# A change to a kernel

A Trainium2 kernel in raw Bass. Each change is traced through the code before it is run; then its result is given, and at the end why.

## The inputs

From the reference program:

~~~python
kernel_name = 'mk_sandwich_d1_jaxref_r8_e04fa8'
_drawn_inputs = setup_inputs
def setup_inputs(seed: int=0):
    np.random.seed(seed)
    _w = jnp.asarray
    def _L0_attn_setup():
        import jax, jax.numpy as jnp
        import numpy as np
        DIM = 256
        HIDDEN = 256
        HEADS = 4
        HD = HIDDEN // HEADS
        EPS = 1e-06
        BATCH = 4
        SEQ = 256
        key = jax.random.key(seed)
        k0, k1, k2, k3 = jax.random.split(key, 4)
        s = 0.02
        x = jax.random.normal(k0, (BATCH, SEQ, DIM), dtype=jnp.float32)
        W_in = jax.random.normal(k1, (HIDDEN, DIM), dtype=jnp.float32) * s
        W_gate = jax.random.normal(k2, (4 * HIDDEN, HIDDEN), dtype=jnp.float32) * s
        b_gate = jnp.zeros((4 * HIDDEN,), dtype=jnp.float32)
        rms_w = jnp.ones((HD,), dtype=jnp.float32)
        W_out = jax.random.normal(k3, (DIM, HIDDEN), dtype=jnp.float32) * s
        return {'x': x, 'W_in': W_in, 'W_gate': W_gate, 'b_gate': b_gate, 'rms_w': rms_w, 'W_out': W_out}
    _L0_attn_in = _L0_attn_setup()
    def _L0_ffn_setup():
        import jax, jax.numpy as jnp
        import numpy as np
        ALPHA = 1.702
        LIMIT = 7.0
        TOP_K = 4
        B, S, H = (1, 128, 256)
        E, D = (16, 256)
        key = jax.random.key(seed)
        ks = jax.random.split(key, 7)
        s = 0.02
        return {'hidden_states': jax.random.normal(ks[0], (B, S, H), dtype=jnp.float32), 'router_weight': jax.random.normal(ks[1], (E, H), dtype=jnp.float32) * s, 'router_bias': jax.random.normal(ks[2], (E,), dtype=jnp.float32) * s, 'gate_up_proj': jax.random.normal(ks[3], (E, H, 2 * D), dtype=jnp.float32) * s, 'gate_up_proj_bias': jax.random.normal(ks[4], (E, 2 * D), dtype=jnp.float32) * s, 'down_proj': jax.random.normal(ks[5], (E, D, H), dtype=jnp.float32) * s, 'down_proj_bias': jax.random.normal(ks[6], (E, H), dtype=jnp.float32) * s}
    _L0_ffn_in = _L0_ffn_setup()
    _d = {'L0_attn_x': _L0_attn_in['x'], 'L0_attn_W_in': _L0_attn_in['W_in'], 'L0_attn_W_gate': _L0_attn_in['W_gate'], 'L0_attn_b_gate': _L0_attn_in['b_gate'], 'L0_attn_rms_w': _L0_attn_in['rms_w'], 'L0_attn_W_out': _L0_attn_in['W_out'], 'L0_ffn_router_weight': _L0_ffn_in['router_weight'], 'L0_ffn_router_bias': _L0_ffn_in['router_bias'], 'L0_ffn_gate_up_proj': _L0_ffn_in['gate_up_proj'], 'L0_ffn_gate_up_proj_bias': _L0_ffn_in['gate_up_proj_bias'], 'L0_ffn_down_proj': _L0_ffn_in['down_proj'], 'L0_ffn_down_proj_bias': _L0_ffn_in['down_proj_bias']}
    _x0 = _d['L0_attn_x']
    _d['L0_attn_x'] = jax.random.normal(jax.random.fold_in(jax.random.key(seed), 1), (16, 256, 256), dtype=_x0.dtype)
    del _x0
    return _d
def setup_inputs(seed=0):
    import zlib
    import numpy as np
    out = dict(_drawn_inputs(seed))
    spreads = {'L0_attn_b_gate': (0.0, 0.1), 'L0_attn_rms_w': (1.0, 0.2)}
    factors = {}
    for name, (base, spread) in spreads.items():
        noise = np.random.default_rng([zlib.crc32(name.encode()), seed]).standard_normal(out[name].shape)
        drawn = base * np.exp(spread * noise) if base else spread * noise
        out[name] = jnp.asarray(drawn.astype(out[name].dtype))
    for name, factor in factors.items():
        out[name] = (out[name] * factor).astype(out[name].dtype)
    return out
~~~

## The kernel

This version passes the check below. Parts that the changes do not touch are left out, as marked.

~~~python
import concourse.bass as bass
from concourse import mybir
from contextlib import ExitStack
import math
import numpy as np
P = 128
BATCH, SEQ, DIM = 16, 256, 256
TOKENS = BATCH * SEQ
HEADS, HD = 4, 64
PAIRS = 2
KT = DIM // P
BLK = 512
BT = BLK // P
NBLK = TOKENS // BLK
NTILE = TOKENS // P
GATES = 4 * DIM
CHUNKS = GATES // P
E, TOPK, FF = 16, 4, 256
ROW = DIM + 2 * E
# ... lines 20 to 34 stand in the diff
COUNT_AT = 1
LATE = TILES - EARLY
SPARE = TILES - ZROWS // P
LIMIT, ALPHA = 7.0, 1.702
GLU_TOP = LIMIT * (1.0 + math.tanh(LIMIT * ALPHA / 2))
# ... lines 40 to 46 stand in the diff
GU0 = PARTS_DN + 1
SLOTS = PARTS + 2
XRING = 5
CONV_DN = ((1, 4), (1, 6), (2, 2), (2, 4), (2, 6), (3, 2), (3, 4), (3, 6))
CONV_GU = ((4, 4), (4, 6), (5, 2), (5, 4), (5, 6), (6, 2), (6, 4), (6, 6), (7, 2), (7, 4), (7, 6),
           (8, 0), (8, 2), (8, 4), (8, 5), (8, 6))
SQUARE_AT = (((0, 4),) * 2 + ((0, 5),) * 2 + ((0, 6),) * 2 + ((0, 7),) * 2
             + ((1, 2), (1, 3), (1, 3), (1, 5), (1, 5), (1, 7), (1, 7))
             + ((2, 0),) + ((2, 4),) * 3 + ((2, 5),) + ((3, 0),) + ((3, 4),) * 3)
X_BITS, A_BITS = 11, 9
C_IDENT, C_HALF, C_IOTA, C_BASE, C_DEST, C_SEL = 0, 128, 130, 146, 162, 178
C_PAD = C_SEL + 8 * P
C_SPARE = C_PAD + 2 * E
C_LEN = C_SPARE + 2 * SPARE
DUMP0 = TOKENS
B_TRI, B_ONE = 0, 128
B_LEN = 256
# ... lines 64 to 82 left out
class Link:
    def __init__(self, eng, sem):
        self.eng, self.sem, self.n = eng, sem, 0
# ... lines 86 to 91 left out
    def send(self, ins):
        ins.then_inc(self.sem, 1)
        self.n += 1
        return self.n
    def wait(self, count):
        self.eng.wait_ge(self.sem, count)
def build(nc, x, w_in, w_gate, b_gate, rms_w, w_out, w_router, b_router, w_gu, b_gu, w_dn, b_dn,
# ... lines 99 to 104 left out
    ds = bass.ds
    ctx = ExitStack()
    with ctx:
        def sb(name, shape, dt=f32):
            return ctx.enter_context(nc.sbuf_tensor(name, shape, dt))
        def sem(name):
            return ctx.enter_context(nc.semaphore(name))
# ... lines 112 to 116 left out
        sums = [nc.dram_tensor(f"sums{a}", [TOKENS + (E + SPARE) * P, DIM], f32, kind="Internal").ap() for a in range(SUMS)]
        X = sb("X", [P, XRING * BT, DIM])
        W = sb("W", [P, SLOTS * PART])
# ... lines 120 to 122 left out
        x2_own = sb("x2_own", [P, PART])
# ... lines 124 to 131 left out
        PS = ctx.enter_context(nc.psum_tensor("PS", [P, 8, 512], f32))
        W16 = W[:, :].bitcast(f16)
        KBf = W[:, 0:B_LEN]
# ... lines 135 to 137 left out
        at = [0]
        def cut(n, parts=P):
            lo = at[0]
            at[0] += n
            assert at[0] <= ARENA
            return arena[0:parts, lo:lo + n]
        WcT = cut(KT * GATES).rearrange("p (k g) -> p k g", k=KT)
        xn = cut(BT * DIM).rearrange("p (j d) -> p j d", j=BT)
        xT = cut(KT * BLK).rearrange("p (k t) -> p k t", k=KT)
        g_i, g_c, g_f = [cut(PART).rearrange("p (k t) -> p k t", k=PAIRS) for _ in range(3)]
        cell = cut(PART).rearrange("p (k t) -> p k t", k=PAIRS)
        stage = at[0]
        g_o = [cut(PART).rearrange("p (k t) -> p k t", k=PAIRS) for _ in range(2)]
        csq = cut(PART).rearrange("p (k t) -> p k t", k=PAIRS)
        cn = hT = csq
        yn_flat = cut(PART)
        yn = yn_flat.rearrange("p (j d) -> p j d", j=BT)
        x2T = yn_flat.rearrange("p (k t) -> p k t", k=KT)
        WoT = cut(PAIRS * DIM).rearrange("p (k g) -> p k g", k=PAIRS)
        WrT = cut(KT * E).rearrange("p (k g) -> p k g", k=KT)
        rows_flat = [cut(BT * ROW) for _ in range(2)]
        rows = [r.rearrange("p (j d) -> p j d", j=BT) for r in rows_flat]
        rows16 = [r.bitcast(f16) for r in rows]
        WgT = arena[:, stage:stage + KT * GATES].rearrange("p (k g) -> p k g", k=KT)
        WiT = arena[:, stage + KT * GATES:stage + KT * GATES + KT * DIM].rearrange("p (k g) -> p k g", k=KT)
        brow, nrow = [r[0:E, 0:2 * FF] for r in rows_flat]
        x2 = x2_own[:, :].rearrange("p (j d) -> p j d", j=BT)
        junk = W16[:, GU0 * 2 * PART:GU0 * 2 * PART + PART].bitcast(bf16)
        at[0] = 0
        xrow = [cut(DIM).bitcast(f16) for _ in range(UN)]
        xq = [cut(DIM).bitcast(f16).rearrange("p (k t) -> p k t", k=2 * KT) for _ in range(NX)]
        meta = [cut(2) for _ in range(MU)]
        identY = cut(P)
        xT16 = PS[:, 3, 0:DIM].bitcast(f16)
        ah, al = [[cut(DIM // 2).bitcast(f16).rearrange("p (k t) -> p k t", k=KT) for _ in range(2)]
# ... lines 173 to 184 stand in the diff
            sat[0] += n
            assert sat[0] <= 1024
            v = small[0:parts, lo:lo + n]
            return v if dt == f32 else v.bitcast(dt)
        bG = tiny(CHUNKS)
        rmsw = tiny(1)
        r_sub = tiny(E)
        mv1 = tiny(NTILE * 2).rearrange("p (j s) -> p j s", s=2)
        r1 = tiny(NTILE)
        nv, na, nb_, ny = tiny(NTILE), tiny(NTILE), tiny(NTILE), tiny(NTILE)
        st2 = tiny(BT * 6).rearrange("p (j s) -> p j s", s=6)
        mv2 = tiny(BT * 2).rearrange("p (j s) -> p j s", s=2)
        mv3 = tiny(BT * 2).rearrange("p (j s) -> p j s", s=2)
        mr1 = tiny(NTILE)
        rs = tiny(BT + BT * HEADS + BT)
        r2, mr2, mr3 = tiny(BT), tiny(BT), tiny(BT)
        rT = tiny(P, parts=BT * HEADS)
# ... lines 202 to 210 left out
        r4, mr4 = [[tiny(2 * BT) for _ in range(2)] for _ in range(2)]
        slotf = tiny(BT * TOPK).rearrange("p (j s) -> p j s", s=TOPK)
        slot = [tiny(BT * TOPK, i32) for _ in range(2)]
# ... lines 214 to 218 left out
        ssq = tiny(PARTS)
        peak, peak_all, expo = tiny(1), tiny(1), tiny(1, i32)
        w_scale = [tiny(1), tiny(1)]
        gu_one, gu_inv, act_scale, y_inv = tiny(1), tiny(1), tiny(1), tiny(1)
        gu_hi, gu_lo, glu_hi, tanh_scale = tiny(1), tiny(1), tiny(1), tiny(1)
        oh = sb("oh", [P, BT, TOPK, E])
        prod = sb("prod", [P, BT, TOPK, E])
        spread = prod[:, 0:2, :, :].rearrange("p j k e -> p (j k e)")
        ident16 = sb("ident16", [P, P], f16)
        slot_e = sb("slot_e", [P, BT, E])
        chosen = sb("chosen", [P, BT, E], bf16)
        before = sb("before", [P, E], bf16)
        mstep = sb("mstep", [P, E])
        passed = prod[:, 0, 0, :]
        e_base = spread[0:1, :]
        nth = K[:, C_DEST:C_DEST + 1]
        s_const, s_w, s_gate, s_bdn = sem("s_const"), sem("s_w"), sem("s_gate"), sem("s_bdn")
# ... lines 236 to 242 stand in the diff
        hi_ready, lo_ready, one_ready = sem("hi_ready"), sem("lo_ready"), sem("one_ready")
        wc_mm, wc_copy, half_b, kb_ready = sem("wc_mm"), sem("wc_copy"), sem("half_b"), sem("kb_ready")
        xn_ready, xT_mm, xT_ready = sem("xn_ready"), sem("xT_mm"), sem("xT_ready")
        gate_mm, gate_act, f_ready = sem("gate_mm"), sem("gate_act"), sem("f_ready")
        u_ready = sem("u_ready")
        cell_ready, csq_ready, ms_mm = sem("cell_ready"), sem("csq_ready"), sem("ms_mm")
        rms_ready, rT_mm, rT_ready, rb_mm = sem("rms_ready"), sem("rT_mm"), sem("rT_ready"), sem("rb_mm")
        cn_ready, tanh_ready, h_ready = sem("cn_ready"), sem("tanh_ready"), sem("h_ready")
        y_mm, r2_ready, yn_ready = sem("y_mm"), sem("r2_ready"), sem("yn_ready")
        r1_ready, r3_ready = sem("r1_ready"), sem("r3_ready")
        x2_ready, x2T_mm, x2T_ready = sem("x2_ready"), sem("x2T_mm"), sem("x2T_ready")
        log_mm, wdiff, wexp_ready = sem("log_mm"), sem("wdiff"), sem("wexp_ready")
        chosen_ready, rank_mm, before_ready = sem("chosen_ready"), sem("rank_mm"), sem("before_ready")
        slot_ready = sem("slot_ready")
        rows_sent = [sem(f"rows_sent{b}") for b in range(2)]
        rows_free = sem("rows_free")
        v_link = sem("v_link")
        cnt_mm, cols_ready = sem("cnt_mm"), sem("cols_ready")
        tab_mm, tab_ready, pad_sent = sem("tab_mm"), sem("tab_ready"), sem("pad_sent")
# ... lines 262 to 275 stand in the diff
        out_sent = sem("out_sent")
        block = ctx.enter_context(nc.Block())
        x_v = x.rearrange("(n p) d -> p n d", p=P)
        out_v = out.rearrange("(n p) d -> p n d", p=P)
        def steps(step):
            for s in range(NBLK + 2):
                step(s)
        def block_x(b):
            return X[:, BT * (b % XRING):BT * (b % XRING + 1), :]
        def order(n):
            return PARTS_GU + n if n < PARTS_DN else n - PARTS_DN
        def place(c):
            return c - PARTS_GU if c >= PARTS_GU else GU0 + c
        def held(table, top, eng, first, n):
            _, values = nc.values_load_multi_w_load_instructions(
                table[0:1, ds(first, n)], engines=[eng], min_val=0, max_val=top,
                skip_runtime_bounds_check_because="the table holds counts, capped at the last spare tile")
            return values
        def part(j):
            return (0, j, EARLY - j) if j < EARLY else (1, j - EARLY, TILES - j)
        def acc_bank(j):
            return j % 2 if j < EARLY else (j - EARLY + 2) % 3
        def tiles(step, eng=None, name=None):
            known = []
            for j in range(TILES + D_LAG):
                if name and j + 2 >= len(known) and len(known) < TILES:
                    h, at, left = part(len(known))
                    if at == 0:
                        eng.wait_ge(tab_ready, h + 1)
                    known += held(tab_e[h], E - 1, name, at, min(HELD, left))
                if name:
                    step(j, known[j] if j < TILES else None, known[j - D_LAG] if j >= D_LAG else None)
                else:
                    step(j)
        def source(c):
            return W[:, (place(c) + 1) * PART:(place(c) + 2) * PART]
        def halves(c):
            both = W16[:, place(c) * 2 * PART:(place(c) + 1) * 2 * PART].rearrange(
                "p (e h x) -> p h e x", e=2 if c >= PARTS_GU else 1, h=2)
            return both[:, 0, :, :], both[:, 1, :, :]
        def on(s0, lag):
            return 0 <= s0 - lag < NBLK
        @block.sync
        def _(sp):
            sp.sem_inc(rows_free, 2)
# ... lines 321 to 327 stand in the diff
            sp.dma_start(K[:, :], cst).then_inc(s_const, 16)
            load_x(1)
            sp.dma_start(KBf, cstb).then_inc(s_const, 16)
            sp.dma_start(WoT, w_out).then_inc(s_w, 16)
            sp.dma_start(WrT[:, 0, :], w_router[:, 0, :]).then_inc(s_w, 16)
            sp.dma_start(WrT[0:P - 1, 1, :], w_router[0:P - 1, 1, :]).then_inc(s_w, 16)
            sp.dma_start(WrT[P - 1:P, 1, :], b_router[P - 1:P, :]).then_inc(s_w, 16)
            sp.dma_start(bG, b_gate).then_inc(s_w, 16)
            sp.dma_start(rmsw, rms_w).then_inc(s_w, 16)
            sp.dma_start(brow, b_gu).then_inc(s_w, 16)
            sp.dma_start(nrow, last_rows.rearrange("o e x -> (o e) x")).then_inc(nrow_in, 16)
            sp.dma_start(r_sub, w_router[P - 1:P, KT - 1, :].to_broadcast([P, E])).then_inc(s_w, 16)
            for b in range(2, XRING):
                load_x(b)
            for c in range(0, PARTS_DN, 2):
                sp.dma_start(W[:, (c + 1) * PART:(c + 3) * PART], w_dn[:, c * PART:(c + 2) * PART]).then_inc(s_down, 16)
            for c in range(0, PARTS_GU, 2):
                sp.dma_start(W[:, (GU0 + 1 + c) * PART:(GU0 + 3 + c) * PART],
                             w_gu[:, c * PART:(c + 2) * PART]).then_inc(s_moe[c // 2], 16)
# ... lines 347 to 351 left out
            def store_x1(t):
                sp.wait_ge(r3_ready, t + 1)
                sp.dma_start(out_v[:, BT * t:BT * (t + 1), :], block_x(t)).then_inc(x1_sent, 16)
# ... lines 355 to 362 left out
            sp.dma_start(W[P - 1:P, (GU0 + 1) * PART:(GU0 + 1 + PARTS_GU) * PART]
                         .rearrange("o (e k x) -> o e k x", e=E, k=KT)[:, :, KT - 1, :],
                         bias_mem.rearrange("(o e) x -> o e x", o=1)).then_inc(bias_in, 16)
            for b in range(XRING + 1, NBLK):
                ring_x(b)
            sp.wait_ge(zero_ready, 1)
            for a in range(SUMS):
                sp.dma_start(sums[a][0:TOKENS, :].rearrange("(n p) d -> p n d", p=P),
# ... lines 371 to 374 left out
            for t in range(NBLK - XRING, NBLK):
                store_x1(t)
            def pads():
                pad = K[:, C_PAD - DIM:C_SPARE]
                first = held(tab_pad, E * REGION - P, mybir.EngineType.SP, 0, E)
                for e in range(E):
                    sp.dma_start(routed[ds(first[e], P), :], pad).then_inc(pad_sent, 16)
                sp.wait_ge(pad_sent, 16 * (E + 2))
            sp.wait_ge(gate_mm, NBLK * CHUNKS)
            rows_at, pairs_at = [], []
            for j in range(TILES):
                h, at, left = part(j)
                if at == 0:
                    sp.wait_ge(tab_ready, h + 1)
                    if h:
                        pads()
                    for lane in range(2):
                        sp.wait_ge(rows_sent[lane], 16 * (BT * TOPK // 2) * (NBLK if h else EARLY_AT + 1))
                if len(rows_at) == j:
                    top = PAD0 + (SPARE - 1) * P
                    rows_at += held(tab_row[h], top, mybir.EngineType.SP, at, min(HELD, left))
                    pairs_at += held(tab_m[h], top * (ROW // 2) + DIM // 2 + E - 1, mybir.EngineType.SP, at, min(HELD, left))
                u = j % UN
                if j >= UN:
# ... lines 399 to 410 stand in the diff
        def _(pe):
            mm = nc.tensor.matmul
            pe.wait_ge(s_gate, 16 * 2)
            for n in range(2):
                for m in range(KT):
                    for k in range(KT):
                        last = mm(PS[:, 2 * n + m, :], WiT[:, k, m * P:(m + 1) * P],
                                  WgT[:, k, n * 512:(n + 1) * 512], start=(k == 0), stop=(k == KT - 1))
                    last.then_inc(wc_mm, 1)
            def keep_busy(count, bank):
                for _ in range(count):
                    mm(PS[:, bank, 0:B_LEN], triB, KB[:, :], start=True, stop=True)
            def transposes_x(t):
                pe.wait_ge(xn_ready, t + 1)
                for k in range(KT):
                    for j in range(BT):
                        last = nc.tensor.transpose(PS[:, k, j * P:(j + 1) * P], xn[:, j, k * P:(k + 1) * P], ident)
# ... lines 428 to 510 left out
            def step(s):
                new, mid, old = on(s, 0), on(s, 1), on(s, 2)
                for c in range(CHUNKS):
                    if (s, c) == (NBLK, 2):
# ... lines 515 to 543 left out
            pe.wait_ge(low_done, PARTS)
            def row_transposes(j):
                pe.wait_ge(x_in[j % UN], 16 * (j // UN + 1))
                if j >= 1:
                    pe.wait_ge(xq_ready, j)
                for k in range(2 * KT):
                    last = nc.tensor.transpose(xT16[:, k * P:(k + 1) * P], xrow[j % UN][:, k * P:(k + 1) * P], ident16[:, :])
                last.then_inc(x_mm, 1)
            def gate_up(j, e):
# ... lines 553 to 556 left out
                w = W16[:, ds(e * (2 * PART) + GU0 * 2 * PART, 2 * PART)]
                for k in range(KT):
                    hi, lo = [w[:, h * PART + k * 2 * FF:h * PART + (k + 1) * 2 * FF] for h in range(2)]
# ... lines 560 to 569 left out
            def down(j, e):
# ... lines 571 to 574 left out
                w = W16[:, ds(e * PART, PART)]
                for k in range(KT):
                    hi, lo = [w[:, h * PART // 2 + k * DIM:h * PART // 2 + (k + 1) * DIM] for h in range(2)]
# ... lines 578 to 581 left out
            def tile_step(j, new, old):
                if j + 1 < TILES:
                    row_transposes(j + 1)
                if 0 <= j - A_LAG < TILES:
# ... lines 586 to 588 left out
                if j < TILES:
                    gate_up(j, new)
                if j == COUNT_AT:
                    pe.wait_ge(before_ready, NBLK + 1)
# ... lines 593 to 604 left out
            def biases(g):
                pe.wait_ge(sT_ready, g + 1)
                if g >= 3:
                    pe.wait_ge(t_ready, g - 2)
                for u in range(BT):
                    last = mm(PS[:, 2 * (g % 3) + u // 2, (u % 2) * DIM:(u % 2 + 1) * DIM],
                              sT[g][:, u * P:(u + 1) * P], Bdn[:, :], start=True, stop=True)
                last.then_inc(bias_mm, 1)
            pe.wait_ge(y2_ready, TILES + 2)
# ... lines 614 to 616 left out
            for g in range(NBLK):
                biases(g)
                if g + 2 < NBLK:
                    transpose_weights(g + 2)
        @block.scalar
        def _(act):
# ... lines 623 to 647 left out
            def norm_x(t):
                for j in range(BT):
                    n = slice(BT * t + j, BT * t + j + 1)
                    last = nc.scalar.activation(xn[:, j, :], block_x(t)[:, j, :], ACT.Identity,
                                                bias=mr1[:, n], scale=r1[:, n])
                last.then_inc(xn_ready, 1)
            def norm_x1(t):
                act.wait_ge(r3_ready, t + 1)
                if t:
                    act.wait_ge(lo_ready, t)
                for j in range(BT):
                    last = nc.scalar.activation(x2[:, j, 0:DIM - 1], block_x(t)[:, j, 0:DIM - 1],
                                                ACT.Identity, bias=mr3[:, j:j + 1], scale=rs[:, j:j + 1])
                last.then_inc(x2_ready, 1)
            def row_high(t):
# ... lines 663 to 665 left out
                act.wait_ge(rows_free, t + 1)
# ... lines 667 to 693 left out
            def squares(n):
                c = order(n)
                if c == PARTS_GU:
                    act.wait_ge(s_down, 16 * PARTS_DN // 2)
# ... lines 698 to 701 left out
            def high(n):
# ... lines 703 to 705 left out
                if n == PARTS_DN:
                    act.wait_ge(scale_ready, 2)
                    act.wait_ge(bias_in, 16)
                if n:
                    act.wait_ge(low_done, n)
# ... lines 711 to 713 left out
            def weight_work(s, c):
                for n, at in enumerate(SQUARE_AT):
                    if at == (s, c):
                        squares(n)
                for n, at in enumerate(CONV_DN + CONV_GU):
                    if at == (s, c):
# ... lines 720 to 748 left out
            act.wait_ge(r1_ready, 1)
            norm_x(0)
            evac_x(0)
            act.wait_ge(half_b, 1)
            steps(step)
            def evac_row(j):
                act.wait_ge(x_mm, j + 1)
                if j >= NX:
                    act.wait_ge(gu_mm, j + 1 - NX)
                copy(xq[j % NX].rearrange("p k t -> p (k t)"), xT16).then_inc(xq_ready, 1)
            def tile_step(j):
                if j + 1 < TILES:
                    evac_row(j + 1)
                if 0 <= j - A_LAG < TILES:
                    t = j - A_LAG
                    act.wait_ge(aT_mm, t + 1)
                    copy(ah[t % 2], PS[:, 4 + t % 2, 0:FF].rearrange("p (k t) -> p k t", k=KT),
# ... lines 766 to 775 stand in the diff
                    act.wait_ge(gu_mm, j + 1)
                    nc.scalar.activation(sg[j % NB], PS[:, acc_bank(j), 0:FF], ACT.Tanh, scale=tanh_scale).then_inc(sg_ready, 1)
            evac_row(0)
            tiles(tile_step)
            def evac_weights(g):
                act.wait_ge(sT_mm, g + 1)
                copy(sT[g], PS[0:E, 6 + g % 2, :]).then_inc(sT_ready, 1)
            def norm_z(g):
                act.wait_ge(rz_ready, g // 2 + 1)
                n, m = (g // 2) % 2, (g % 2) * BT
                for u in range(BT):
                    last = nc.scalar.activation(z[g][:, u, :], z[g][:, u, :], ACT.Identity,
                                                bias=mr4[n][:, m + u:m + u + 1], scale=r4[n][:, m + u:m + u + 1])
                last.then_inc(yz_ready, 1)
            for g in range(4):
                evac_weights(g)
            for g in range(NBLK):
                norm_z(g)
                if g + 4 < NBLK:
                    evac_weights(g + 4)
        @block.gpsimd
        def _(pool):
            def wait(s, n):
                pool.wait_ge(s, n)
                if not isinstance(n, int):
                    pool.nop(nofuse=True)
            def scatter(t):
                b = t % 2
                per = BT * TOPK // 2
                pool.wait_ge(slot_ready, t + 1)
                pool.wait_ge(lo_ready, t + 1)
                for jk in range(BT * TOPK):
                    lane = jk % 2
# ... lines 809 to 817 stand in the diff
                    pool.wait_ge(s_moe[e // 2], 16)
                    pool.wait_ge(squared, 2 + PARTS_DN + e + 1)
                pool.dma_start(W[:, (GU0 + 1 + e) * PART:(GU0 + 2 + e) * PART].rearrange("p (k x) -> p k x", k=KT),
                               neg_mem[e:e + 1, :].unsqueeze(1).to_broadcast([P, KT, 2 * FF]),
                               accum_op=ALU.add).then_inc(minus_done, 16)
# ... lines 823 to 836 stand in the diff
                pool.wait_ge(yz_ready, g + 1)
                pool.dma_start(out_v[:, BT * g:BT * (g + 1), :], z[g], accum_op=ALU.add).then_inc(out_sent, 16)
        @block.vector
        def _(dve):
            v = nc.vector
            L = Link(dve, v_link)
            def newton(w, o, last=None):
                a, b, y, s = na[:, 0:w], nb_[:, 0:w], ny[:, 0:w], nv[:, 0:w]
                L(v.tensor_scalar(a.bitcast(i32), s.bitcast(i32), 1, None, ALU.logical_shift_right))
                L(v.tensor_scalar(y.bitcast(i32), a.bitcast(i32), -1.0, MAGIC, ALU.mult, ALU.add))
                for n in range(3):
                    L(v.tensor_tensor(a, y, y, ALU.mult))
                    L(v.scalar_tensor_tensor(b, a, -0.5, s, ALU.mult, ALU.mult))
                    (last if last and n == 2 else L)(
                        v.scalar_tensor_tensor(y if n < 2 else o, b, 1.5, y, ALU.add, ALU.mult))
            v.memset(zero[:, :], 0.0).then_inc(zero_ready, 1)
            v.memset(before[:, :], 0.0).then_inc(before_ready, 1)
            v.memset(x2[:, :, DIM - 1:DIM], 1.0).then_inc(one_ready, 1)
            def stats_x(b):
                for j in range(BT):
                    last = v.bn_stats(st2[:, j, :], block_x(b)[:, j, :])
                L(last, True)
                for j in range(BT):
                    last = v.bn_aggr(mv1[:, BT * b + j, :], st2[:, j, :])
                L(last)
            def norms_x(lo, hi):
                L(v.tensor_scalar(nv[:, 0:hi - lo], mv1[:, lo:hi, 1], LN_EPS, None, ALU.add))
# ... lines 864 to 870 stand in the diff
            v.tensor_scalar(bG[:, 4:8], bG[:, 4:8], 0.5, None, ALU.mult).then_inc(half_b, 1)
            v.tensor_tensor(WrT[:, 0, :], WrT[:, 0, :], r_sub, ALU.subtract).then_inc(wr_ready, 1)
            v.tensor_tensor(WrT[0:P - 1, 1, :], WrT[0:P - 1, 1, :], r_sub[0:P - 1, :], ALU.subtract).then_inc(wr_ready, 1)
            v.tensor_scalar(brow[:, FF:2 * FF], brow[:, FF:2 * FF], 1.0, None, ALU.add).then_inc(brow_ready, 1)
            dve.wait_ge(nrow_in, 16)
            v.tensor_scalar(nrow, nrow, -1.0, None, ALU.mult).then_inc(nrow_ready, 1)
            dve.wait_ge(s_const, 32)
# ... lines 878 to 888 stand in the diff
                dve.wait_ge(gate_act, 8 * t + 4)
                L(v.tensor_tensor(g_i, g_i, g_c, ALU.mult))
                dve.sem_inc(u_ready, 1)
                dve.wait_ge(f_ready, t + 1)
                for q in range(PAIRS):
                    for b in range(BLK // SEQ):
                        w = slice(b * SEQ, (b + 1) * SEQ)
                        last = v.tensor_tensor_scan(cell[:, q, w], g_f[:, q, w], g_i[:, q, w], 0.0,
                                                    ALU.mult, ALU.add)
                last.then_inc(cell_ready, 1)
            def stats(src, mv, eps):
                dve.nop(nofuse=True)
                for j in range(BT):
                    last = v.bn_stats(st2[:, j, :], src(j))
                L(last, True)
                for j in range(BT):
                    last = v.bn_aggr(mv[:, j, :], st2[:, j, :])
                L(last)
                L(v.tensor_scalar(nv[:, 0:BT], mv[:, :, 1], eps, None, ALU.add))
            def residual(t):
                dve.wait_ge(yn_ready, t + 1)
                L(v.tensor_tensor(block_x(t), block_x(t), yn, ALU.add))
                stats(lambda j: block_x(t)[:, j, :], mv3, LN_EPS)
            def block_norms(t, mid, old, ahead):
                if not old:
                    L(v.memset(nv[:, 0:BT], 1.0))
                if ahead:
                    L(v.tensor_scalar(nv[:, BT + BT * HEADS:2 * BT + BT * HEADS], mv1[:, BT * ahead:BT * (ahead + 1), 1],
                                      LN_EPS, None, ALU.add))
                if mid:
# ... lines 919 to 924 left out
                    w = BT + BT * HEADS + (BT if ahead else 0)
# ... lines 926 to 930 left out
                if ahead:
                    n = slice(BT * ahead, BT * (ahead + 1))
# ... lines 933 to 937 left out
            def y_norm(done=r2_ready):
                a, b, y, x = na[:, 0:BT], nb_[:, 0:BT], ny[:, 0:BT], nv[:, 0:BT]
                n = L.send(v.tensor_scalar(a.bitcast(i32), x.bitcast(i32), 1, None, ALU.logical_shift_right))
                yield
                L.wait(n)
                n = L.send(v.tensor_scalar(y.bitcast(i32), a.bitcast(i32), -1.0, MAGIC, ALU.mult, ALU.add))
                for turn in range(3):
                    yield
                    L.wait(n)
                    n = L.send(v.tensor_tensor(a, y, y, ALU.mult))
                    yield
                    L.wait(n)
                    n = L.send(v.scalar_tensor_tensor(b, a, -0.5, x, ALU.mult, ALU.mult))
                    yield
                    L.wait(n)
                    n = L.send(v.scalar_tensor_tensor(r2 if turn == 2 else y, b, 1.5, y, ALU.add, ALU.mult))
                yield
                L.wait(n)
# ... lines 956 to 980 left out
            def row_low(t):
                dve.wait_ge(hi_ready, t + 1)
                v.scalar_tensor_tensor(rows16[t % 2][:, :, DIM:2 * DIM], x2, float(2 ** X_BITS),
                                       rows16[t % 2][:, :, 0:DIM], ALU.mult, ALU.subtract).then_inc(lo_ready, 1)
            def row_tails(t):
                def product(src):
                    return L.send(v.tensor_tensor(prod[:, :, :, :], oh[:, :, :, :], src.unsqueeze(3).to_broadcast(JK),
                                                  ALU.mult))
                def total(o):
                    return L.send(v.tensor_reduce(o, prod[:, :, :, :].rearrange("p j k e -> p j e k"), AX, ALU.add))
                Wb = Wd[:, ds(BT * t, BT), :]
                dve.wait_ge(wexp_ready, t + 1)
                m = L.send(v.tensor_reduce(wsum, wexp, AX, ALU.add))
                tails = rows[t % 2][:, :, DIM:ROW].rearrange("p j (e two) -> p j e two", two=2)
                L.send(v.tensor_copy(tails[:, :, :, 0].bitcast(i32), dest.unsqueeze(2).to_broadcast([P, BT, E])))
                yield
                L.wait(m)
                m = L.send(v.reciprocal(wsum, wsum))
                yield
                L.wait(m)
                L.send(v.tensor_scalar(dest, dest, float(BLK), None, ALU.add))
                n = L.send(v.tensor_tensor(wexp, wexp, wsum.unsqueeze(2).to_broadcast([P, BT, TOPK]), ALU.mult))
                yield
                L.wait(n)
                n = product(wexp)
                yield
                L.wait(n)
                n = total(Wb)
                yield
                L.wait(n)
                n = L.send(v.tensor_scalar(tails[:, :, :, 1], Wb, 0.5, None, ALU.mult))
                yield
                L.wait(n)
# ... lines 1014 to 1025 left out
            def peak_row(which):
                lo, hi = ((0, PARTS_GU), (PARTS_GU, PARTS))[which]
                dve.wait_ge(squared, 1 + (PARTS_DN if which else PARTS))
                L(v.tensor_reduce(peak, ssq[:, lo:hi], AX, ALU.max))
                v.tensor_copy(spread, peak.to_broadcast([P, P])).then_inc(peak_ready, 1)
            def scales(which):
# ... lines 1032 to 1050 left out
                else:
                    power(w_scale[1], -1, 205)
                    L(power(y_inv, 1, 49 - A_BITS))
                dve.sem_inc(scale_ready, 1)
            lows = [0]
            def low():
# ... lines 1057 to 1061 left out
                v.scalar_tensor_tensor(lo, source(order(n)).rearrange("p (e x) -> p e x", e=e), w_scale[e - 1],
                                       hi, ALU.mult, ALU.subtract).then_inc(low_done, 1)
            def table_cols(h):
# ... lines 1065 to 1083 left out
                dve.sem_inc(cols_ready, 1)
# ... lines 1085 to 1098 left out
                L(v.tensor_scalar(e_base[:, 0:n], e_at, float(DIM // 2), None, ALU.add))
                v.tensor_copy(tab_row[h][:, :], row_at)
                v.scalar_tensor_tensor(tab_m[h][:, :], row_at, float(ROW // 2), e_base[:, 0:n], ALU.mult,
                                       ALU.add).then_inc(tab_ready, 1)
            def step(s):
                mid, old = on(s, 1), on(s, 2)
                if mid:
                    scan(s - 1)
                if s == 1:
                    peak_row(1)
                if s == 4:
                    scales(0)
                if old:
                    residual(s - 2)
                if on(s, 3):
                    row_low(s - 3)
                if s in (2, 3, 4, 5, 6, 7, 8):
# ... lines 1116 to 1122 stand in the diff
                if s == 1:
                    scales(1)
                if on(s, 3):
                    list(row_tails(s - 3))
                if s in (2, 3, 5, 6, 7, 8):
                    low()
                if s == 8:
                    low()
                if s == NBLK + 1:
                    slots(s - 3)
                if mid:
                    scale_cell(s - 1)
                    if on(s, 3):
                        slots(s - 3)
                    hidden(s - 1)
                if s == 8:
                    low()
                if s == NBLK:
# ... lines 1141 to 1155 left out
                if s == NBLK + 1:
# ... lines 1157 to 1159 left out
                    assert lows[0] == PARTS
# ... lines 1161 to 1163 left out
                v.scalar_tensor_tensor(al[j % 2], PS[:, 4 + j % 2, 0:FF].rearrange("p (k t) -> p k t", k=KT),
                                       act_scale, ah[j % 2], ALU.mult, ALU.subtract).then_inc(al_ready, 1)
            def tile_step(j):
                if 0 <= j - A_LAG < TILES:
                    a_low(j - A_LAG)
                if j < TILES:
                    b = j % NB
                    acc = PS[:, acc_bank(j), :]
                    dve.wait_ge(sg_ready, j + 1)
                    L.send(v.tensor_scalar(up[j % 2], acc[:, FF:2 * FF], gu_hi, gu_lo, ALU.min, ALU.max))
                    L(v.scalar_tensor_tensor(glu[j % 2], sg[b], 1.0, acc[:, 0:FF], ALU.add, ALU.mult))
                    v.scalar_tensor_tensor(act_[b], glu[j % 2], glu_hi, up[j % 2], ALU.min, ALU.mult).then_inc(act_ready, 1)
                if j == COUNT_AT:
                    dve.wait_ge(cnt_mm, 1)
                    L(v.tensor_tensor(tab_pad[:, :], PS[0:1, 2, 0:E], K[0:1, C_BASE:C_BASE + E], ALU.add))
                    L(v.tensor_scalar(cnt_i, PS[:, 2, 0:E], float(P - 1), None, ALU.add))
                    table_cols(1)
# ... lines 1181 to 1198 stand in the diff
                L(last)
                for u in range(2 * BT):
                    last = v.bn_aggr(mv4[:, u, :], st4[:, u, :])
                L(last)
                L(v.tensor_scalar(nv[:, 0:2 * BT], mv4[:, :, 1], LN_EPS, None, ALU.add))
                if p >= 2:
                    dve.wait_ge(yz_ready, 2 * p - 2)
                newton(2 * BT, r4[p % 2])
                v.scalar_tensor_tensor(mr4[p % 2], mv4[:, :, 0], -1.0, r4[p % 2], ALU.mult, ALU.mult).then_inc(rz_ready, 1)
            for p in range(NBLK // 2):
                two_groups(p)
def kernel(**inputs):
    import concourse.bacc as bacc
    from concourse.bass_utils import run_bass_kernel_spmd
    a = {n: np.asarray(inputs[n]) for n in inputs}
    def tiles_of(w):
        return np.ascontiguousarray(w.reshape(-1, P, w.shape[-1]).transpose(1, 0, 2))
# ... lines 1216 to 1244 left out
~~~

## The check

Each version is built for the chip and then run in the instruction-level simulator with its race detector on. The run must end, and the outputs must be finite and agree with the reference within bounds. A version can fail by a data race, a semaphore race, a deadlock, NaN or inf, wrong values, a read of memory that it has not written, or a refusal by the build. The simulator fills memory that was never written with NaN and refuses most reads of bytes that still belong to an earlier tile.

## Change 1, to the kernel above

~~~diff
--- before.py
+++ after.py
@@ -20,15 +20,14 @@
 REGION = TOKENS + P
 PAD0 = E * REGION
 ZROWS = TOKENS * TOPK
-TILES = -(-(ZROWS + E * (P - 1)) // P)
+TILES = (ZROWS + E * (P - 1)) // P
 UN = 8
+YU = 12
 ARENA = 15136
 MU = 16
 NB = 3
 NX = 3
 A_LAG, D_LAG = 3, 4
-TURNS = -(-TILES // UN)
-TILES = TURNS * UN
 HELD = 12
 EARLY = 16
 EARLY_AT = 4
@@ -40,7 +39,8 @@
 EXP_LOW = 40
 LN_EPS, RMS_EPS = 1e-5, 1e-6
 MAGIC = float(0x5F3759DF)
-SUMS = 2
+SUMS = 3
+SWITCH = 96
 PART = 1024
 PARTS_GU, PARTS_DN = E * KT * 2 * FF // PART, E * KT * DIM // PART
 PARTS = PARTS_GU + PARTS_DN
@@ -173,12 +173,14 @@
                   for _ in range(2)]
         up, glu = [[cut(FF) for _ in range(2)] for _ in range(2)]
         sg, act_ = [[cut(FF) for _ in range(NB)] for _ in range(2)]
-        yb = [cut(DIM) for _ in range(UN)]
+        yb = [cut(DIM) for _ in range(YU)]
         dst = [m[:, 0:1].bitcast(u32) for m in meta]
         wgt = [m[:, 1:2] for m in meta]
-        sT = [W[0:E, (SUMS * NBLK * PART + g * BLK):(SUMS * NBLK * PART + (g + 1) * BLK)] for g in range(NBLK)]
-        z, z2 = [[W[:, n * PART:(n + 1) * PART].rearrange("p (u d) -> p u d", u=BT) for n in range(a * NBLK, (a + 1) * NBLK)]
-                 for a in range(SUMS)]
+        sT = [W[0:E, (GU0 + NBLK) * PART + g * BLK:(GU0 + NBLK) * PART + (g + 1) * BLK] for g in range(NBLK)]
+        z, z2 = [[W[:, (at + n) * PART:(at + n + 1) * PART].rearrange("p (u d) -> p u d", u=BT) for n in range(NBLK)]
+                 for at in (0, GU0)]
+        z3 = [cut(PART) for _ in range(NBLK - 3)]
+        z3 += [x2_own[:, :], W[:, PARTS_DN * PART:GU0 * PART], W[:, (SLOTS - 1) * PART:SLOTS * PART]]
         sat = [0]
         def tiny(n, dt=f32, parts=P):
             lo = sat[0]
@@ -236,7 +238,7 @@
         s_moe = [sem(f"s_moe{n}") for n in range(PARTS_GU // 2)]
         squared, peak_ready, peak_mm = sem("squared"), sem("peak_ready"), sem("peak_mm")
         scale_ready, high_done, low_done = sem("scale_ready"), sem("high_done"), sem("low_done")
-        s_x = [sem(f"s_x{b}") for b in range(NBLK)]
+        blk_in = [sem(f"blk_in{b}") for b in range(NBLK)]
         nrow_in, nrow_ready, nrow_out, minus_done = sem("nrow_in"), sem("nrow_ready"), sem("nrow_out"), sem("minus_done")
         bias_in, bias_out, brow_ready = sem("bias_in"), sem("bias_out"), sem("brow_ready")
         s_down, wr_ready = sem("s_down"), sem("wr_ready")
@@ -262,14 +264,13 @@
         x_in = [sem(f"x_in{u}") for u in range(UN)]
         x_mm, xq_ready, ident16_ready = sem("x_mm"), sem("xq_ready"), sem("ident16_ready")
         meta_in = [sem(f"meta_in{u}") for u in range(MU)]
-        identY_ready = sem("identY_ready")
         gu_mm = sem("gu_mm")
         sg_ready, act_ready = sem("sg_ready"), sem("act_ready")
         aT_mm, ah_ready, al_ready, y2_mm = sem("aT_mm"), sem("ah_ready"), sem("al_ready"), sem("y2_mm")
         y2_ready = sem("y2_ready")
-        y_sent = [sem(f"y_sent{u}") for u in range(UN)]
-        z_in = [sem(f"z_in{n}") for n in range(NBLK)]
+        y_sent = [sem(f"y_sent{u}") for u in range(YU)]
         z2_in = [sem(f"z2_in{n}") for n in range(NBLK)]
+        z3_in = sem("z3_in")
         zero_ready, zero_sent, x1_sent = sem("zero_ready"), sem("zero_sent"), sem("x1_sent")
         sT_mm, sT_ready = sem("sT_mm"), sem("sT_ready")
         bias_mm, t_ready, rz_ready, yz_ready = sem("bias_mm"), sem("t_ready"), sem("rz_ready"), sem("yz_ready")
@@ -321,7 +322,7 @@
             sp.sem_inc(squared, 1)
             sp.sem_inc(y2_ready, 2)
             def load_x(b):
-                sp.dma_start(block_x(b), x_v[:, BT * b:BT * (b + 1), :]).then_inc(s_x[b], 16)
+                sp.dma_start(block_x(b), x_v[:, BT * b:BT * (b + 1), :]).then_inc(blk_in[b], 16)
             sp.dma_start(WiT, w_in).then_inc(s_gate, 16)
             sp.dma_start(WgT, w_gate).then_inc(s_gate, 16)
             load_x(0)
@@ -399,12 +400,21 @@
                     sp.wait_ge(x_mm, j + 1 - UN)
                 sp.dma_start(xrow[u], routed16[ds(rows_at[j], P), 0:2 * DIM]).then_inc(x_in[u], 16)
                 if j >= MU:
-                    sp.wait_ge(y_sent[u], 16 * (j // UN - 1))
+                    sp.wait_ge(y_sent[(j - MU) % YU], 16 * ((j - MU) // YU + 1))
+                g, spare_turn = divmod(j - SWITCH - MU, 2)
+                if j == SWITCH + MU:
+                    sp.wait_ge(low_done, PARTS)
+                    sp.wait_ge(lo_ready, NBLK)
+                    for i in range(SWITCH - YU, SWITCH):
+                        sp.wait_ge(y_sent[i % YU], 16 * (i // YU + 1))
+                if 0 <= g < NBLK and not spare_turn:
+                    sp.dma_start(z3[g].rearrange("p (u d) -> p u d", u=BT),
+                                 sums[2][BLK * g:BLK * (g + 1), :].rearrange("(u p) d -> p u d", p=P)).then_inc(z3_in, 16)
                 sp.dma_start(meta[j % MU], pairs[ds(pairs_at[j], P, ROW // 2), :]).then_inc(meta_in[j % MU], 16)
-            for u in range(UN):
-                sp.wait_ge(y_sent[u], 16 * TURNS)
+            for u in range(YU):
+                sp.wait_ge(y_sent[u], 16 * len(range(u, TILES, YU)))
             for g in range(NBLK):
-                sp.dma_start(z[g], sums[0][BLK * g:BLK * (g + 1), :].rearrange("(u p) d -> p u d", p=P)).then_inc(z_in[g], 16)
+                sp.dma_start(z[g], sums[0][BLK * g:BLK * (g + 1), :].rearrange("(u p) d -> p u d", p=P)).then_inc(blk_in[g], 32)
                 sp.dma_start(z2[g], sums[1][BLK * g:BLK * (g + 1), :].rearrange("(u p) d -> p u d", p=P)).then_inc(z2_in[g], 16)
             sp.wait_ge(out_sent, 16 * NBLK)
         @block.tensor
@@ -766,10 +776,10 @@
                          scale=act_scale).then_inc(ah_ready, 1)
                 if j >= D_LAG:
                     t = j - D_LAG
-                    u = t % UN
+                    u = t % YU
                     act.wait_ge(meta_in[t % MU], 16 * (t // MU + 1))
-                    if t >= UN:
-                        act.wait_ge(y_sent[u], 16 * (t // UN))
+                    if t >= YU:
+                        act.wait_ge(y_sent[u], 16 * (t // YU))
                     act.wait_ge(y2_mm, t + 1)
                     copy(yb[u], PS[:, 6 + t % 2, 0:DIM], scale=wgt[t % MU]).then_inc(y2_ready, 1)
                 if j < TILES:
@@ -809,9 +819,10 @@
                     idx = slot[b][:, jk:jk + 1].bitcast(u32)
                     pool.indirect_dma_start(routed, bass.IndirectOffsetOnAxis(ap=idx, axis=0),
                                             rows[b][:, jk // TOPK, :], None).then_inc(rows_sent[lane], 16)
-                for lane in range(2):
-                    pool.wait_ge(rows_sent[lane], 16 * per * (t + 1))
-                pool.sem_inc(rows_free, 1)
+                if t + 2 < NBLK:
+                    for lane in range(2):
+                        pool.wait_ge(rows_sent[lane], 16 * per * (t + 1))
+                    pool.sem_inc(rows_free, 1)
             pool.wait_ge(nrow_out, 16)
             for e in range(E):
                 if e % 2 == 0:
@@ -823,14 +834,15 @@
             for t in range(NBLK):
                 scatter(t)
             for j in range(TILES):
-                u = j % UN
+                u = j % YU
                 pool.wait_ge(meta_in[j % MU], 16 * (j // MU + 1))
                 if j == 0:
                     pool.wait_ge(zero_sent, 16 * SUMS)
                 pool.wait_ge(y2_ready, j + 3)
-                if j >= SUMS:
-                    pool.wait_ge(y_sent[(j - SUMS) % UN], 16 * ((j - SUMS) // UN + 1))
-                pool.indirect_dma_start(sums[j % SUMS], bass.IndirectOffsetOnAxis(ap=dst[j % MU], axis=0),
+                last = j - (SUMS if j < SWITCH + 2 else 2)
+                if last >= 0:
+                    pool.wait_ge(y_sent[last % YU], 16 * (last // YU + 1))
+                pool.indirect_dma_start(sums[j % SUMS if j < SWITCH else j % 2], bass.IndirectOffsetOnAxis(ap=dst[j % MU], axis=0),
                                         yb[u], None, compute_op=ALU.add).then_inc(y_sent[u], 16)
             pool.wait_ge(x1_sent, 16 * NBLK)
             for g in range(NBLK):
@@ -864,7 +876,7 @@
                 newton(hi - lo, r1[:, lo:hi])
                 v.scalar_tensor_tensor(mr1[:, lo:hi], mv1[:, lo:hi, 0], -1.0, r1[:, lo:hi], ALU.mult,
                                        ALU.mult).then_inc(r1_ready, 1)
-            dve.wait_ge(s_x[0], 16)
+            dve.wait_ge(blk_in[0], 16)
             stats_x(0)
             norms_x(0, BT)
             dve.wait_ge(s_w, 16 * 8)
@@ -878,11 +890,11 @@
             v.tensor_copy(ident16[:, :], ident).then_inc(ident16_ready, 1)
             v.tensor_copy(KB[:, :], KBf).then_inc(kb_ready, 1)
             L(v.tensor_copy(dest, K[:, C_DEST:C_DEST + BT]))
-            dve.wait_ge(s_x[1], 16)
+            dve.wait_ge(blk_in[1], 16)
             stats_x(1)
             norms_x(BT, 2 * BT)
             for b in range(2, XRING):
-                dve.wait_ge(s_x[b], 16)
+                dve.wait_ge(blk_in[b], 16)
                 stats_x(b)
             norms_x(2 * BT, XRING * BT)
             def scan(t):
@@ -1116,7 +1128,7 @@
                     low()
                 ahead = s + 2 if XRING <= s + 2 < NBLK else 0
                 if ahead:
-                    dve.wait_ge(s_x[ahead], 16)
+                    dve.wait_ge(blk_in[ahead], 16)
                     stats_x(ahead)
                 if mid or old:
                     block_norms(s - 1, mid, old, ahead)
@@ -1181,18 +1193,28 @@
                 if j == COUNT_AT + 3:
                     table_ints(1)
             tiles(tile_step)
+            def first(g):
+                if g == 0:
+                    dve.wait_ge(z3_in, 16 * NBLK)
+                dve.wait_ge(bias_mm, g + 1)
+                v.scalar_tensor_tensor(z3[g], z3[g], y_inv, PS[:, 2 * (g % 3):2 * (g % 3) + 2, :].rearrange("p b x -> p (b x)"),
+                                       ALU.mult, ALU.add).then_inc(t_ready, 1)
             def total(g):
                 flat, flat2 = [a[g].rearrange("p u d -> p (u d)") for a in (z, z2)]
-                dve.wait_ge(z_in[g], 16)
-                dve.wait_ge(bias_mm, g + 1)
-                L(v.scalar_tensor_tensor(flat, flat, y_inv, PS[:, 2 * (g % 3):2 * (g % 3) + 2, :].rearrange("p b x -> p (b x)"),
-                                         ALU.mult, ALU.add))
+                dve.wait_ge(t_ready, g + 1)
+                dve.wait_ge(blk_in[g], 32)
+                n = L.send(v.scalar_tensor_tensor(flat, flat, y_inv, z3[g], ALU.mult, ALU.add))
                 dve.wait_ge(z2_in[g], 16)
-                v.scalar_tensor_tensor(flat, flat2, y_inv, flat, ALU.mult, ALU.add).then_inc(t_ready, 1)
+                L.wait(n)
+                return L.send(v.scalar_tensor_tensor(flat, flat2, y_inv, flat, ALU.mult, ALU.add))
+            for g in range(3):
+                first(g)
             def two_groups(p):
                 for h in range(2):
-                    total(2 * p + h)
-                dve.wait_ge(t_ready, 2 * p + 2)
+                    n = total(2 * p + h)
+                for g in range(2 * p + 3, min(2 * p + 5, NBLK)):
+                    first(g)
+                L.wait(n)
                 for h in range(2):
                     for u in range(BT):
                         last = v.bn_stats(st4[:, BT * h + u, :], z[2 * p + h][:, u, :])
~~~

### Trace

1. Hunks in order.
 - Constants: `TILES` is floored, `YU = 12` added, `TURNS` dropped, `SUMS = 3`, `SWITCH = 96`.
 - Buffers: `yb` has 12 slots; `sT`, `z2` move in `W`; `z3` is new.
 - Semaphores: `s_x` becomes `blk_in` and takes over from `z_in`; `y_sent` has 12; `z3_in` is new; `identY_ready` goes.
 - SP: meta wait re-indexed, `z3` loads from j = 112, final waits recounted, z loads add 32 to `blk_in[g]`.
 - ACT: `yb` indexed by `YU`.
 - Pool: `rows_free` signal skipped for the last two blocks; sums rotation 3, then 2.
 - DVE: renamed waits; `first(g)` takes the bias bank, `total(g)` is rewritten, `two_groups` interleaves them.

2. Tile count. ZROWS = 4096 * 4 = 16384, so (16384 + 16*127)//128 = 18416//128 = 143. The largest possible sum of ceilings over 16 experts is 143, so the floor suffices. SPARE = 15, LATE = 127. `held` takes `min(HELD, left)`: ten chunks of 12 and one of 7 in the late half. The host code that fills `C_SPARE` is left out.

3. Arena, in fp32 columns. xrow 2048, xq 768, meta 32, identY 128 reach 2976. ah/al 512, up/glu 1024, sg/act_ 1536 reach 6048. yb 12*256 reaches 9120, and five z3 blocks of 1024 reach 14240. The limit is 15136, so 896 columns (3584 bytes) per partition remain.

4. Slots of `W`. PARTS_GU = 16, PARTS_DN = 8, GU0 = 9, SLOTS = 26. z is slots 0..7, z3[6] slot 8, z2 slots 9..16, sT slots 17..20, z3[7] slot 25. These are disjoint. Gate-up halves occupy 9..24 and down halves 0..7, so slots 8 and 25 hold only raw weight sources, last read by `low`. `sp.wait_ge(low_done, PARTS)` stands before the z3 loads.

5. Are the other z3 bytes free at j = 112? x2_own is closed by `lo_ready` at NBLK on its printed last reader. The arena blocks cover `rows_flat[0]` and part of `rows_flat[1]`. Scatters of blocks 6 and 7 no longer have a Pool wait, but SP at j = 16 already waited `rows_sent` for NBLK blocks on both lanes. The older phase-one buffers lie behind tile 95's send, which depends on PE, ACT and DVE tile work.

6. `rows_free`: SP adds 2 and Pool adds one for t = 0..5, total 8. ACT's largest wait is `t + 1` = 8. That count is exact.

7. Sums ordering. j = 95 uses sums 2; j = 96 uses sums 0 after tile 93; j = 97 uses sums 1 after 94; j = 98 uses sums 0 with last = 96; j = 99 uses sums 1 with last = 97. Each accumulate follows the previous one on its buffer, as the Trainium skill's DMA page demands for accumulating DMAs. SP waits tiles 84..95 before reading sums[2], and older tiles are chained behind them.

8. `y_sent` reuse. Tile j+12 needs ACT's `y_sent[u]` wait on tile j before its copy, so increments on one slot are serial. The last counts are 12 for u < 11 and 11 for u = 11, matching 143. The meta wait at j names tile j-16, with value 16*((j-16)//12+1). At j = 112 that is tile 96, slot 0, value 144.

9. `blk_in[g]`: x adds 16, z adds 32, and `total` waits for 32 out of 48. The Trainium skill's DMA page says the issuing sequencer adds the excess of an increment above 16, so on the chip 16 + 16 can meet this wait before z has landed. If the simulator posts 32 at completion, the order holds. The printed lines do not settle which, so this stays a possible race.

10. Final phase, PSUM banks. `biases(g)` for g >= 3 waits `t_ready` at g-2, and `first(g-3)` gives exactly that increment. In `total(g)`, `t_ready >= g+1` covers z3[g], and `L.wait(n)` orders the two writes of flat. The operands are legal: `first` has one PSUM tensor input, `total` has none.

11. Can DVE's new order run ahead of what ACT supplies? DVE issues first(0), first(1), first(2), then two_groups(0): total(0), total(1), then `for g in range(2 * p + 3, min(2 * p + 5, NBLK))`, which at p = 0 is g = 3 and 4. Only after these come the statistics and the `rz_ready` increment.

12. first(3) waits `bias_mm` 4, which needs `sT_ready` 4. ACT runs `for g in range(4): evac_weights(g)`, giving 4, so first(3) proceeds.

13. first(4) does `dve.wait_ge(bias_mm, 5)`. PE's biases(4) begins with `pe.wait_ge(sT_ready, g + 1)`, i.e. 5. The fifth increment comes from evac_weights(4), which ACT issues only after norm_z(0) in `norm_z(g)` / `if g + 4 < NBLK: evac_weights(g + 4)`.

14. norm_z(0) starts with `act.wait_ge(rz_ready, g // 2 + 1)`, i.e. 1. The only printed `rz_ready` increment is at the end of `two_groups`, behind first(4) in DVE's stream. The cycle is DVE first(4) -> PE biases(4) -> ACT evac_weights(4) -> ACT norm_z(0) -> DVE rz_ready.

15. Does another increment break it? SP's printed opening increments are `rows_free`, `squared` and `y2_ready`; none names `sT_ready`, `bias_mm` or `rz_ready`. In the old order two_groups(0) needed only bias_mm 2 and two_groups(1) only 4, while two_groups(2) came after norm_z(0) and norm_z(1) had released evacuations 4 and 5. The old loop therefore ran; reading ahead to g = 4 exceeds the four evacuations in hand.

16. Weighing. The cycle of steps 13 and 14 depends on no timing or data, so every schedule stops there with no output stored by Pool. The `blk_in` wait is reached a little earlier but is only a possible race. The forecast is a hang in the final phase.

Verdict before the run: it deadlocks (chance of passing: 4 in 100).

### Result

The version failed with a semaphore race.

~~~text
SemaphoreRace: DVE (I-20700) waits for semaphore $118 blk_in0 >= 32, which can be met part-way through SP (I-2569) (incremented it to 48): on hardware the wait may pass before all of it has landed.
~~~

## Trying a fix

Step 9 found it: `blk_in0` reaches 48 from 16 for x and 32 for z, while `total(0)` on DVE waits for 32. A z increment of 16 makes that count exact. Steps 13 and 14 found a second fault, the `first(4)` cycle, cured by five evacuations up front.

~~~diff
--- before.py
+++ after.py
@@ -415,5 +415,5 @@
                 sp.wait_ge(y_sent[u], 16 * len(range(u, TILES, YU)))
             for g in range(NBLK):
-                sp.dma_start(z[g], sums[0][BLK * g:BLK * (g + 1), :].rearrange("(u p) d -> p u d", p=P)).then_inc(blk_in[g], 32)
+                sp.dma_start(z[g], sums[0][BLK * g:BLK * (g + 1), :].rearrange("(u p) d -> p u d", p=P)).then_inc(blk_in[g], 16)
                 sp.dma_start(z2[g], sums[1][BLK * g:BLK * (g + 1), :].rearrange("(u p) d -> p u d", p=P)).then_inc(z2_in[g], 16)
             sp.wait_ge(out_sent, 16 * NBLK)
@@ -798,10 +798,10 @@
                                                 bias=mr4[n][:, m + u:m + u + 1], scale=r4[n][:, m + u:m + u + 1])
                 last.then_inc(yz_ready, 1)
-            for g in range(4):
+            for g in range(5):
                 evac_weights(g)
             for g in range(NBLK):
                 norm_z(g)
-                if g + 4 < NBLK:
-                    evac_weights(g + 4)
+                if g + 5 < NBLK:
+                    evac_weights(g + 5)
         @block.gpsimd
         def _(pool):
~~~

Each `blk_in[g]` now ends at 32, so the wait counts both loads whole. `evac_weights(4)` needs PE only past `biases(2)`, which needs no statistics; evacuations 5 and 6 follow `rz_ready` 1 and evacuation 7 follows `rz_ready` 2, so every `first(g)` can proceed. The `sT` blocks are disjoint. The left-out body of `transpose_weights` probably waits only for its bank's earlier evacuation. The remaining risk is a hidden overlap in the reused buffers. Chance of passing: 80 in 100.

The patched version passed the check.

The pass confirms both hunks together, not on a chip; neither was run alone, so the hang cure is not proven separately. The patch cures the count. It keeps the change whole, though `norm_z(0)` now stands behind `evac_weights(4)`. Waiting for 48 in `total(g)` would also make the count exact; that was not run. That `evac_weights(4)` needs PE only past `biases(2)` rests partly on left-out lines; the forecast marks only the body of `transpose_weights` as a guess.

## Why change 1 failed

The deciding rule is in the message and in the Trainium skill's DMA page: only the full count shows that the data has landed. The page adds that, on this kind of queue, the issuing sequencer supplies the excess above 16. If the excess comes before the data, the semaphore already stands at 32, and on a chip `total` could then read old bytes of `W`. That harm was not run.

In the starting kernel, `z_in[g]` received one increment of 16 and was waited at 16.

The trace in hindsight. Step 9 had the right lines and arithmetic, but left the matter open with "If the simulator posts 32 at completion, the order holds". That assumed the check judges only the increments as they happen to arrive. The check lists a semaphore race as a failure of its own, and a wait that one DMA's increment can meet part-way is that failure.

Step 16 then ranked the hang first although it noted that the `blk_in` wait is "reached a little earlier". DVE's order, `total(0)` before `first(4)`, already put the race first.

The hang of steps 13 and 14 follows from the code but was not run to: the failing run stopped earlier. The patched version does not have it, because `for g in range(5)` evacuates the fifth weight tile before `norm_z(0)`, which gives `biases(4)` its `sT_ready` of 5.

To carry over. When a DMA's completion increment is merged onto a semaphore that already counts another DMA, add up the increments through that DMA and check that the wait equals that total.
